# A change to a kernel

A Trainium2 kernel in Tile for eight cores. Each change is traced through the code before it is run; then its result is given, and at the end why.

## The inputs

From the reference program:

~~~python
kernel_name = 'mk_seq_postln_d1_jaxref_r8_d2a7df'
_drawn_inputs = setup_float32
def setup_float32(seed: int=0):
    np.random.seed(seed)
    _w = jnp.asarray
    def _L0_attn_setup():
        import jax, jax.numpy as jnp
        import numpy as np
        B, N, DIM = (2, 256, 128)
        H = 16
        HD = DIM // H
        key = jax.random.key(0)
        ks = jax.random.split(key, 4)
        x = jax.random.normal(ks[0], (B, N, DIM), dtype=jnp.float32)
        w_qkv = jax.random.normal(ks[1], (DIM, 3 * DIM), dtype=jnp.float32) / np.sqrt(DIM)
        w_proj = jax.random.normal(ks[2], (DIM, DIM), dtype=jnp.float32) / np.sqrt(DIM)
        b_proj = jax.random.normal(ks[3], (DIM,), dtype=jnp.float32) * 0.01
        return {'x': x, 'w_qkv': w_qkv, 'w_proj': w_proj, 'b_proj': b_proj}
    _L0_attn_in = _L0_attn_setup()
    def _L0_ffn_setup():
        import jax, jax.numpy as jnp
        import numpy as np
        D_MODEL = 128
        H_SHARED = 256
        H_ROUTED = 128
        N_EXPERTS = 8
        TOP_K = 2
        key = jax.random.key(0)
        ks = jax.random.split(key, 8)
        B, T = (2, 256)
        sc_d = 1.0 / np.sqrt(D_MODEL)
        sc_hs = 1.0 / np.sqrt(H_SHARED)
        sc_hr = 1.0 / np.sqrt(H_ROUTED)
        return {'x': jax.random.normal(ks[0], (B, T, D_MODEL), dtype=jnp.float32), 'router_w': jax.random.normal(ks[1], (N_EXPERTS, D_MODEL), dtype=jnp.float32) * sc_d, 'router_bias': jnp.zeros((N_EXPERTS,), dtype=jnp.float32), 'sw1': jax.random.normal(ks[2], (D_MODEL, H_SHARED), dtype=jnp.float32) * sc_d, 'sw3': jax.random.normal(ks[3], (D_MODEL, H_SHARED), dtype=jnp.float32) * sc_d, 'sw2': jax.random.normal(ks[4], (H_SHARED, D_MODEL), dtype=jnp.float32) * sc_hs, 'ew1': jax.random.normal(ks[5], (N_EXPERTS, D_MODEL, H_ROUTED), dtype=jnp.float32) * sc_d, 'ew2': jax.random.normal(ks[6], (N_EXPERTS, H_ROUTED, D_MODEL), dtype=jnp.float32) * sc_hr}
    _L0_ffn_in = _L0_ffn_setup()
    _d = {'L0_attn_x': _L0_attn_in['x'], 'L0_attn_w_qkv': _L0_attn_in['w_qkv'], 'L0_attn_w_proj': _L0_attn_in['w_proj'], 'L0_attn_b_proj': _L0_attn_in['b_proj'], 'L0_ffn_router_w': _L0_ffn_in['router_w'], 'L0_ffn_router_bias': _L0_ffn_in['router_bias'], 'L0_ffn_sw1': _L0_ffn_in['sw1'], 'L0_ffn_sw3': _L0_ffn_in['sw3'], 'L0_ffn_sw2': _L0_ffn_in['sw2'], 'L0_ffn_ew1': _L0_ffn_in['ew1'], 'L0_ffn_ew2': _L0_ffn_in['ew2']}
    _x0 = _d['L0_attn_x']
    _d['L0_attn_x'] = jax.random.normal(jax.random.fold_in(jax.random.key(0), 1), (8, 1024, 128), dtype=_x0.dtype)
    del _x0
    return _d
def setup_float32(seed=0):
    import zlib
    import numpy as np
    out = dict(_drawn_inputs(seed))
    spreads = {'L0_ffn_router_bias': (0.0, 0.1)}
    factors = {}
    for name, (base, spread) in spreads.items():
        noise = np.random.default_rng([zlib.crc32(name.encode()), seed]).standard_normal(out[name].shape)
        drawn = base * np.exp(spread * noise) if base else spread * noise
        out[name] = jnp.asarray(drawn.astype(out[name].dtype))
    for name, factor in factors.items():
        out[name] = (out[name] * factor).astype(out[name].dtype)
    return out
def setup_inputs():
    return {k: jnp.asarray(v).astype(jnp.bfloat16) for k, v in setup_float32(0).items()}
~~~

## The kernel

This version passes the check below. Lines that stand in the diff are not repeated here, as marked.

~~~python
import concourse.tile as tile
from concourse import bass, mybir
from concourse.masks import make_identity
from concourse.kernels.custom_comms.mesh import tile_mesh_allgather_device
# ... lines 5 to 19 stand in the diff
    nc = tc.nc
    out = outs[0]
# ... lines 22 to 44 stand in the diff
        nc.sync.dma_start(out=sw1[:], in_=ins["L0_ffn_sw1"][:, :])
        sw3 = cp.tile([128, 256], BF, name="sw3")
        nc.sync.dma_start(out=sw3[:], in_=ins["L0_ffn_sw3"][:, :])
        sw2 = cp.tile([128, 2, D], BF, name="sw2")
        nc.sync.dma_start(out=sw2[:], in_=ins["L0_ffn_sw2"].rearrange("(k p) d -> p k d", p=128))
        ew1 = cp.tile([128, E, 128], BF, name="ew1")
        nc.sync.dma_start(out=ew1[:], in_=ins["L0_ffn_ew1"].rearrange("e d h -> d e h"))
        ew2 = cp.tile([128, E, D], BF, name="ew2")
# ... lines 53 to 117 stand in the diff
                nc.vector.scalar_tensor_tensor(out=dst, in0=c[:], scalar=1.5, in1=dst, op0=OP.add, op1=OP.mult)
        def layernorm(dst, y, n):
            st = wp.tile([128, n, 6], F32, name="ln_st")
            mv = wp.tile([128, n, 2], F32, name="ln_mv")
            rs = wp.tile([128, n], F32, name="ln_rs")
            for t in range(n):
                nc.vector.bn_stats(out=st[:, t, :], in_=y[:, t, :])
            for t in range(n):
                nc.vector.bn_aggr(out=mv[:, t, :], in_=st[:, t, :])
            rsqrt(rs[:], mv[:, :, 1], n)
            for t in range(n):
                nc.vector.tensor_scalar(
# ... lines 130 to 312 stand in the diff
~~~

## The check

Each version is built for the chip and then run in the instruction-level simulator with its race detector on. The run must end, and the outputs must be finite and agree with the reference within bounds. A version can fail by a data race, a semaphore race, a deadlock, NaN or inf, wrong values, a read of memory that it has not written, or a refusal by the build. The simulator fills memory that was never written with NaN and refuses most reads of bytes that still belong to an earlier tile. Tile gives a tile its slot at its first write; tiles of one tag take their slots in the order in which the code first writes them, while other ready work may be reordered; a deadlock over slots is found when the kernel is built.

## Change 1, to the kernel above

~~~diff
--- before.py
+++ after.py
@@ -5,15 +5,23 @@
 BF = mybir.dt.bfloat16
 F32 = mybir.dt.float32
 I32 = mybir.dt.int32
+I16 = mybir.dt.int16
 ACTF = mybir.ActivationFunctionType
 OP = mybir.AluOpType
+ET = mybir.EngineType
 NT = 1024
 H = 16
 HD = 8
 D = 128
 E = 8
-SCALE = HD ** -0.5
-UPS = 3
+LOG2E = 1.4426950408889634
+LN2 = 0.6931471805599453
+QS = (HD ** -0.5) * LOG2E * 128.0
+ESC = LN2 / 128.0
+PA = 0.33203125
+PB = 0.66796875
+BLOCKS = [(0, 4), (4, 2), (6, 2)]
+NDVE = [[2, 8, 8, 8], [2, 2, 2, 2], [2, 2, 2, 0]]
 def input_shard_spec():
     return {"L0_attn_x": (("core_a", "core_b", "hbm"), None, None)}
 def kernel(tc, ins, outs):
@@ -22,23 +30,28 @@
     x = ins["L0_attn_x"]
     with (
         tc.sbuf_pool(name="const", bufs=1) as cp,
-        tc.sbuf_pool(name="pp", bufs=4) as pp,
+        tc.sbuf_pool(name="pp", bufs=8) as pp,
+        tc.sbuf_pool(name="dp", bufs=4) as dp,
         tc.sbuf_pool(name="work", bufs=2) as wp,
-        tc.psum_pool(name="ps", bufs=2) as ps,
+        tc.psum_pool(name="psa", bufs=2) as psa,
+        tc.psum_pool(name="psd", bufs=1) as psd,
         tc.psum_pool(name="pav", bufs=1) as pav,
-        tc.psum_pool(name="pm", bufs=1) as pm,
+        tc.psum_pool(name="pm", bufs=2) as pm,
+        tc.tile_pool(name="dr", bufs=2, space=bass.MemoryType.DRAM) as dr,
+        tc.manual_schedule(engines={ET.PE, ET.Activation}),
     ):
         X = cp.tile([128, 8, D], BF, name="X")
-        nc.sync.dma_start(out=X[:, 0:4, :], in_=x[0].rearrange("(p t) c -> p t c", t=8)[:, 0:4, :])
-        nc.scalar.dma_start(out=X[:, 4:8, :], in_=x[0].rearrange("(p t) c -> p t c", t=8)[:, 4:8, :])
+        xr = x[0].rearrange("(p t) c -> p t c", t=8)
         W = cp.tile([128, 384], BF, name="W")
-        nc.sync.dma_start(out=W[:], in_=ins["L0_attn_w_qkv"][:, :])
+        nc.sync.dma_start(out=X[:, 0:4, :], in_=xr[:, 0:4, :])
+        nc.scalar.dma_start(out=W[:], in_=ins["L0_attn_w_qkv"][:, :])
+        nc.sync.dma_start(out=X[:, 4:8, :], in_=xr[:, 4:8, :])
         rw8 = cp.tile([8, 128], BF, name="rw8")
         nc.sync.dma_start(out=rw8[:], in_=ins["L0_ffn_router_w"][:, :])
         rbias = cp.tile([128, 8], BF, name="rbias")
         nc.sync.dma_start(out=rbias[:], in_=ins["L0_ffn_router_bias"][:].unsqueeze(0).to_broadcast([128, 8]))
-        bproj = cp.tile([128, D], BF, name="bproj")
-        nc.sync.dma_start(out=bproj[:], in_=ins["L0_attn_b_proj"][:].unsqueeze(0).to_broadcast([128, D]))
+        bproj = cp.tile([1, D], BF, name="bproj")
+        nc.sync.dma_start(out=bproj[:], in_=ins["L0_attn_b_proj"][:].unsqueeze(0))
         Wp = cp.tile([128, D], BF, name="Wp")
         nc.sync.dma_start(out=Wp[:], in_=ins["L0_attn_w_proj"][:, :])
         sw1 = cp.tile([128, 256], BF, name="sw1")
@@ -53,65 +66,60 @@
         nc.sync.dma_start(out=ew2[:], in_=ins["L0_ffn_ew2"].rearrange("e h d -> h e d"))
         ident = cp.tile([128, 128], BF, name="ident")
         make_identity(nc, ident[:])
+        Wpad = cp.tile([128, 2, H, 32], BF, name="Wpad")
+        nc.vector.memset(Wpad[:], 0.0)
         identf = cp.tile([128, 128], F32, name="identf")
         make_identity(nc, identf[:])
-        Wpad = cp.tile([128, 2, H, 32], BF, name="Wpad")
-        nc.vector.memset(Wpad[:], 0.0)
-        Va = cp.tile([128, 8, H, 9], BF, name="Va")
-        nc.vector.memset(Va[:], 1.0)
+        ones1 = cp.tile([1, 128], BF, name="ones1")
+        nc.vector.memset(ones1[:], 1.0)
         magic = cp.tile([128, 4], I32, name="magic")
         nc.vector.memset(magic[:], 0x5F3759DF)
-        nc.vector.tensor_copy(
-            out=Wpad[:, :, :, 0:8],
-            in_=W[:, 0:256].rearrange("c (q h d) -> c q h d", q=2, h=H),
-        )
+        Va = cp.tile([128, 8, H, 32], BF, name="Va")
+        nc.gpsimd.memset(Va[:], 1.0)
+        VA = cp.tile([128, 8, H, 32], BF, name="VA")
+        VB = cp.tile([128, 8, H, 32], BF, name="VB")
+        nc.gpsimd.memset(VA[:], PA)
+        nc.gpsimd.memset(VB[:], PB)
         xT = cp.tile([128, 8, 128], BF, name="xT")
-        for hf in range(2):
-            xps = ps.tile([128, 4, 128], BF, name="xps", tag="s")
-            for t in range(4):
-                nc.tensor.transpose(xps[:, t, :], X[:, hf * 4 + t, :], ident[:])
-            nc.vector.tensor_copy(out=xT[:, hf * 4:hf * 4 + 4, :], in_=xps[:])
         xTf = xT[:].rearrange("c t p -> c (t p)")
         QT = cp.tile([128, 4, NT], BF, name="QT")
         KT = cp.tile([128, 4, NT], BF, name="KT")
-        def emit_qk(g, qk, half, pool, tag, eng):
-            dst = QT if qk == 0 else KT
+        def xpose(hf, eng):
+            xps = pm.tile([128, 4, 128], BF, name="xps", tag="m")
+            for t in range(4):
+                nc.tensor.transpose(xps[:, t, :], X[:, hf * 4 + t, :], ident[:])
+            if eng == "a":
+                nc.scalar.copy(xT[:, hf * 4:hf * 4 + 4, :], xps[:])
+            else:
+                nc.vector.tensor_copy(out=xT[:, hf * 4:hf * 4 + 4, :], in_=xps[:])
+        def emit_qk(g, qk, half, eng, pool=pm, tag="m"):
             p = pool.tile([128, 512], F32, name="qkps", tag=tag)
             lhs = Wpad[:, qk, 4 * g:4 * g + 4, :].rearrange("c j d -> c (j d)")
             nc.tensor.matmul(p[:], lhsT=lhs, rhs=xTf[:, half * 512:half * 512 + 512], start=True, stop=True)
-            o = dst[:, g, half * 512:half * 512 + 512]
+            o = (QT if qk == 0 else KT)[:, g, half * 512:half * 512 + 512]
+            sc = QS if qk == 0 else 1.0
             if eng == "a":
-                nc.scalar.copy(o, p[:])
+                nc.scalar.activation(out=o, in_=p[:], func=ACTF.Copy, scale=sc)
+            elif qk == 0:
+                nc.vector.tensor_scalar(out=o, in0=p[:], scalar1=sc, scalar2=None, op0=OP.mult)
             else:
                 nc.vector.tensor_copy(out=o, in_=p[:])
-        emit_qk(0, 0, 0, ps, "s", "v")
-        emit_qk(0, 1, 0, ps, "s", "a")
-        emit_qk(0, 1, 1, pav, "av", "v")
-        for hf in range(2):
+        def emit_v(hf):
             vps = pm.tile([128, 4, 128], F32, name="vps", tag="m")
             for t in range(4):
                 nc.tensor.matmul(vps[:, t, :], lhsT=xT[:, hf * 4 + t, :], rhs=W[:, 256:384], start=True, stop=True)
-            nc.vector.tensor_copy(
-                out=Va[:, hf * 4:hf * 4 + 4, :, 0:8],
-                in_=vps[:].rearrange("p t (h d) -> p t h d", h=H),
-            )
-        xb = cp.tile([128, 8, D], F32, name="xb")
-        nc.gpsimd.tensor_add(out=xb[:], in0=X[:], in1=bproj[:].unsqueeze(1).to_broadcast([128, 8, D]))
-        rwT = cp.tile([128, 8], F32, name="rwT")
-        rwp = pm.tile([128, 8], BF, name="rwp", tag="m")
-        nc.tensor.transpose(rwp[:], rw8[:], ident[0:8, 0:8])
-        nc.vector.tensor_copy(out=rwT[:], in_=rwp[:])
-        rbf = cp.tile([128, 8], F32, name="rbf")
-        nc.vector.tensor_copy(out=rbf[:], in_=rbias[:])
+            k = slice(hf * 4, hf * 4 + 4)
+            nc.vector.tensor_copy(out=Va[:, k, :, 0:8], in_=vps[:].rearrange("p t (h d) -> p t h d", h=H))
+            nc.gpsimd.tensor_scalar(out=VA[:, k, :, 0:8], in0=Va[:, k, :, 0:8], scalar1=PA, scalar2=1.0, op0=OP.mult, op1=OP.mult)
+            nc.gpsimd.tensor_scalar(out=VB[:, k, :, 0:8], in0=Va[:, k, :, 0:8], scalar1=PB, scalar2=1.0, op0=OP.mult, op1=OP.mult)
         O = cp.tile([128, 8, H, HD], BF, name="O")
-        EV = cp.tile([128, 8, 8, D], BF, name="EV")
         def rsqrt(dst, var, n):
             a = wp.tile([128, n], F32, name="rs_a")
             nc.vector.tensor_scalar(out=a[:], in0=var, scalar1=1e-5, scalar2=None, op0=OP.add)
             b = wp.tile([128, n], I32, name="rs_b")
             nc.vector.tensor_scalar(out=b[:], in0=a[:].bitcast(I32), scalar1=1, scalar2=None, op0=OP.logical_shift_right)
             nc.vector.tensor_tensor(out=dst.bitcast(I32), in0=magic[:, 0:n], in1=b[:], op=OP.subtract)
-            for _ in range(3):
+            for _ in range(2):
                 c = wp.tile([128, n], F32, name="rs_c")
                 nc.vector.tensor_tensor(out=c[:], in0=dst, in1=dst, op=OP.mult)
                 nc.vector.scalar_tensor_tensor(out=c[:], in0=c[:], scalar=-0.5, in1=a[:], op0=OP.mult, op1=OP.mult)
@@ -130,183 +138,296 @@
                     out=dst[:, t, :], in0=y[:, t, :], scalar1=mv[:, t, 0:1], scalar2=rs[:, t:t + 1],
                     op0=OP.subtract, op1=OP.mult,
                 )
-        def ffn(qb, tail):
-            T = 4
-            tok = slice(qb * T, qb * T + T)
+        def ffn(t0, T, mode):
+            N = T * 128
+            ds = lambda i: bass.ts(i, 128)
+            sx = str(T)
             def bank(shape, dt, name):
-                if tail:
-                    return ps.tile(shape, dt, name=name, tag="s")
                 return pm.tile(shape, dt, name=name, tag="m")
             atp = bank([128, T, 128], BF, "atp")
             for t in range(T):
-                nc.tensor.transpose(atp[:, t, :], O[:, qb * T + t, :, :].rearrange("p h d -> p (h d)"), ident[:])
-            aT = wp.tile([128, T, 128], BF, name="aT")
+                nc.tensor.transpose(atp[:, t, :], O[:, t0 + t, :, :].rearrange("p h d -> p (h d)"), ident[:])
+            aT = wp.tile([128, T, 128], BF, name="aT" + sx)
             nc.vector.tensor_copy(out=aT[:], in_=atp[:])
-            yield
+            yield 2
             yp = bank([128, T, D], F32, "yp")
             for t in range(T):
-                nc.tensor.matmul(yp[:, t, :], lhsT=aT[:, t, :], rhs=Wp[:], start=True, stop=True)
-            y = wp.tile([128, T, D], F32, name="y")
-            nc.vector.tensor_add(out=y[:], in0=yp[:], in1=xb[:, tok, :])
-            yield
-            y1 = wp.tile([128, T, D], F32, name="y1")
-            layernorm(y1, y, T)
-            yield
+                nc.tensor.matmul(yp[:, t, :], lhsT=ident[:], rhs=X[:, t0 + t, :], start=True, stop=False)
+                nc.tensor.matmul(yp[:, t, :], lhsT=ones1[:], rhs=bproj[:], start=False, stop=False)
+                nc.tensor.matmul(yp[:, t, :], lhsT=aT[:, t, :], rhs=Wp[:], start=False, stop=True)
+            y1 = wp.tile([128, T, D], F32, name="y1" + sx, bufs=1)
+            layernorm(y1, yp, T)
+            yield 5
             ytp = bank([128, T, 128], F32, "ytp")
             for t in range(T):
                 nc.tensor.transpose(ytp[:, t, :], y1[:, t, :], identf[:])
-            yT = wp.tile([128, T * 128], BF, name="yT")
-            nc.vector.tensor_copy(out=yT[:], in_=ytp[:].rearrange("d t p -> d (t p)"))
-            yTf = wp.tile([128, T, 128], F32, name="yTf")
-            if tail:
-                nc.scalar.copy(yTf[:], ytp[:])
+            yT = wp.tile([128, N], BF, name="yT" + sx, bufs=1)
+            yTf = wp.tile([128, T, 128], F32, name="yTf" + sx, bufs=1)
+            if mode == "tail":
+                nc.scalar.copy(yT[:], ytp[:].rearrange("d t p -> d (t p)"))
+                nc.vector.tensor_copy(out=yTf[:], in_=ytp[:])
             else:
                 nc.vector.tensor_copy(out=yTf[:], in_=ytp[:])
-            yield
+                nc.gpsimd.tensor_copy(out=yT[:], in_=yTf[:].rearrange("d t p -> d (t p)"))
+            yield 3
             rp = bank([128, T, E], F32, "rp")
             for t in range(T):
                 nc.tensor.matmul(rp[:, t, :], lhsT=yTf[:, t, :], rhs=rwT[:], start=True, stop=True)
-            th = wp.tile([128, T, E], F32, name="th")
+            yield 1
+            th = wp.tile([128, T, E], F32, name="th" + sx)
             nc.scalar.activation(out=th[:], in_=rp[:], func=ACTF.Tanh, scale=0.5)
-            s = wp.tile([128, T, E], F32, name="s")
+            s = wp.tile([128, T, E], F32, name="s" + sx)
             nc.vector.tensor_scalar(out=s[:], in0=th[:], scalar1=0.5, scalar2=0.5, op0=OP.mult, op1=OP.add)
-            sel = wp.tile([128, T, E], F32, name="sel")
+            sel = wp.tile([128, T, E], F32, name="sel" + sx)
             nc.vector.tensor_tensor(out=sel[:], in0=s[:], in1=rbf[:].unsqueeze(1).to_broadcast([128, T, E]), op=OP.add)
-            top = wp.tile([128, T, 8], F32, name="top")
+            top = wp.tile([128, T, 8], F32, name="top" + sx)
             for t in range(T):
                 nc.vector.max(out=top[:, t, :], in_=sel[:, t, :])
             nc.vector.memset(top[:, :, 2:8], -3.0e38)
-            rep = wp.tile([128, T, E], F32, name="rep")
+            rep = wp.tile([128, T, E], F32, name="rep" + sx)
             for t in range(T):
                 nc.vector.match_replace(out=rep[:, t, :], in_to_replace=top[:, t, :], in_values=sel[:, t, :], imm_value=-3.3e38)
-            mask = wp.tile([128, T, E], F32, name="mask")
+            mask = wp.tile([128, T, E], F32, name="mask" + sx)
             nc.vector.tensor_tensor(out=mask[:], in0=rep[:], in1=sel[:], op=OP.not_equal)
-            gs = wp.tile([128, T, E], F32, name="gs")
+            gs = wp.tile([128, T, E], F32, name="gs" + sx)
             nc.vector.tensor_tensor(out=gs[:], in0=mask[:], in1=s[:], op=OP.mult)
-            den = wp.tile([128, T], F32, name="den")
+            den = wp.tile([128, T], F32, name="den" + sx)
             nc.vector.tensor_reduce(out=den[:], in_=gs[:], axis=mybir.AxisListType.X, op=OP.add)
-            ok = wp.tile([128, T], F32, name="ok")
+            ok = wp.tile([128, T], F32, name="ok" + sx)
             nc.vector.tensor_scalar(out=ok[:], in0=den[:], scalar1=1e-9, scalar2=None, op0=OP.is_gt)
-            de = wp.tile([128, T], F32, name="de")
+            de = wp.tile([128, T], F32, name="de" + sx)
             nc.vector.tensor_scalar(out=de[:], in0=den[:], scalar1=1e-9, scalar2=None, op0=OP.add)
-            rc = wp.tile([128, T], F32, name="rc")
+            rc = wp.tile([128, T], F32, name="rc" + sx)
             nc.vector.reciprocal(out=rc[:], in_=de[:])
             nc.vector.tensor_tensor(out=rc[:], in0=rc[:], in1=ok[:], op=OP.mult)
-            hh = wp.tile([128, T], F32, name="hh")
+            hh = wp.tile([128, T], F32, name="hh" + sx)
             nc.vector.tensor_scalar(out=hh[:], in0=ok[:], scalar1=-0.5, scalar2=0.5, op0=OP.mult, op1=OP.add)
-            c1 = wp.tile([128, T, E], F32, name="c1")
+            c1 = wp.tile([128, T, E], F32, name="c1" + sx)
             nc.vector.tensor_tensor(out=c1[:], in0=gs[:], in1=rc[:].unsqueeze(2).to_broadcast([128, T, E]), op=OP.mult)
-            c2 = wp.tile([128, T, E], F32, name="c2")
+            c2 = wp.tile([128, T, E], F32, name="c2" + sx)
             nc.vector.tensor_tensor(out=c2[:], in0=mask[:], in1=hh[:].unsqueeze(2).to_broadcast([128, T, E]), op=OP.mult)
-            comb = wp.tile([128, T, E], BF, name="comb")
+            comb = wp.tile([128, T, E], BF, name="comb" + sx)
             nc.vector.tensor_tensor(out=comb[:], in0=c1[:], in1=c2[:], op=OP.add)
-            yield
-            G = wp.tile([128, E, T * 128], BF, name="G")
-            if tail:
-                for e0 in range(0, E, 3):
-                    n = min(3, E - e0)
-                    hp = ps.tile([128, n, 512], F32, name="hp", tag="s")
-                    for i in range(n):
+            SH = wp.tile([128, 2, N], BF, name="SH" + sx, bufs=1)
+            def shared(k):
+                ap_ = bank([128, N], F32, "ap_")
+                nc.tensor.matmul(ap_[:], lhsT=sw1[:, k * 128:k * 128 + 128], rhs=yT[:], start=True, stop=True)
+                bp = bank([128, N], F32, "bp")
+                nc.tensor.matmul(bp[:], lhsT=sw3[:, k * 128:k * 128 + 128], rhs=yT[:], start=True, stop=True)
+                yield 1
+                ta = wp.tile([128, N], F32, name="ta" + sx, bufs=1)
+                nc.scalar.activation(out=ta[:], in_=ap_[:], func=ACTF.Tanh, scale=0.5)
+                u = wp.tile([128, N], F32, name="u" + sx, bufs=1)
+                nc.vector.scalar_tensor_tensor(out=u[:], in0=ta[:], scalar=1.0, in1=ap_[:], op0=OP.add, op1=OP.mult)
+                nc.vector.scalar_tensor_tensor(out=SH[:, k, :], in0=u[:], scalar=0.5, in1=bp[:], op0=OP.mult, op1=OP.mult)
+                yield 3
+            G = wp.tile([128, E, N], BF, name="G" + sx, bufs=1)
+            GC = wp.tile([128, E, N], BF, name="GC" + sx, bufs=1)
+            per = 1024 // N
+            def gelus():
+                for e0 in range(0, E, per):
+                    hp = psa.tile([128, per, N], F32, name="hp" + sx, tag="s")
+                    for i in range(per):
                         nc.tensor.matmul(hp[:, i, :], lhsT=ew1[:, e0 + i, :], rhs=yT[:], start=True, stop=True)
-                    nc.scalar.activation(out=G[:, e0:e0 + n, :], in_=hp[:], func=ACTF.Gelu)
+                    nc.scalar.activation(out=G[:, e0:e0 + per, :], in_=hp[:], func=ACTF.Gelu)
+            if mode == "tail":
+                yield 0
+                gelus()
+            for k in range(2):
+                yield from shared(k)
+            if mode == "tail":
+                for e in range(E):
+                    cb = bank([128, T, 128], F32, "cb")
+                    for t in range(T):
+                        nc.tensor.matmul(cb[:, t, :], lhsT=comb[:, t, e:e + 1].to_broadcast([128, 128]), rhs=ident[:], start=True, stop=True)
+                    nc.vector.tensor_tensor(out=GC[:, e, :], in0=G[:, e, :], in1=cb[:].rearrange("m t p -> m (t p)"), op=OP.mult)
             else:
-                hS = wp.tile([128, E, T * 128], BF, name="hS", bufs=1)
+                ctp = bank([T * E, 128], BF, "ctp")
+                nc.tensor.transpose(ctp[:], comb[:].rearrange("p t e -> p (t e)"), ident[:])
+                cts = wp.tile([T * E, 128], BF, name="cts" + sx)
+                nc.vector.tensor_copy(out=cts[:], in_=ctp[:])
+                cbd = dr.tile([T * E, 128], BF, name="cbd" + sx)
+                nc.sync.dma_start(out=cbd[:], in_=cts[:])
+                cbs = wp.tile([128, T, E, 128], BF, name="cbs" + sx, bufs=1)
+                nc.sync.dma_start(out=cbs[:].rearrange("q t e p -> q (t e) p"), in_=cbd[:].unsqueeze(0).to_broadcast([128, T * E, 128]))
+                if mode == "late":
+                    yield "late"
+                else:
+                    yield 6
+                gelus()
                 for e in range(E):
-                    hp = bank([128, 512], F32, "hp")
-                    nc.tensor.matmul(hp[:], lhsT=ew1[:, e, :], rhs=yT[:], start=True, stop=True)
-                    nc.vector.tensor_copy(out=hS[:, e, :], in_=hp[:])
-                    yield
-            SH = wp.tile([128, 2, T * 128], BF, name="SH")
-            for k in range(2):
-                ap_ = bank([128, 512], F32, "ap_")
-                nc.tensor.matmul(ap_[:], lhsT=sw1[:, k * 128:k * 128 + 128], rhs=yT[:], start=True, stop=True)
-                ta = wp.tile([128, 512], F32, name="ta")
-                nc.scalar.activation(out=ta[:], in_=ap_[:], func=ACTF.Tanh, scale=0.5)
-                u = wp.tile([128, 512], F32, name="u")
-                nc.vector.scalar_tensor_tensor(out=u[:], in0=ta[:], scalar=1.0, in1=ap_[:], op0=OP.add, op1=OP.mult)
-                yield
-                bp = bank([128, 512], F32, "bp")
-                nc.tensor.matmul(bp[:], lhsT=sw3[:, k * 128:k * 128 + 128], rhs=yT[:], start=True, stop=True)
-                nc.vector.scalar_tensor_tensor(out=SH[:, k, :], in0=u[:], scalar=0.5, in1=bp[:], op0=OP.mult, op1=OP.mult)
-                yield
-            if not tail:
-                nc.scalar.activation(out=G[:], in_=hS[:], func=ACTF.Gelu)
-            GC = wp.tile([128, E, T * 128], BF, name="GC")
-            for e in range(E):
-                cb = bank([128, T, 128], F32, "cb")
-                for t in range(T):
-                    nc.tensor.matmul(cb[:, t, :], lhsT=comb[:, t, e:e + 1].to_broadcast([128, 128]), rhs=ident[:], start=True, stop=True)
-                nc.vector.tensor_tensor(out=GC[:, e, :], in0=G[:, e, :], in1=cb[:].rearrange("m t p -> m (t p)"), op=OP.mult)
-                yield
-            op_ = (pav.tile([128, T, D], F32, name="op_", tag="av") if tail else bank([128, T, D], F32, "op_"))
-            for t in range(T):
+                    eng = nc.gpsimd if e % 3 == 2 else nc.vector
+                    eng.tensor_tensor(out=GC[:, e, :].rearrange("h (t p) -> h t p", t=T), in0=G[:, e, :].rearrange("h (t p) -> h t p", t=T), in1=cbs[:, :, e, :], op=OP.mult)
+                yield 6
+            op_ = bank([128, T, D], F32, "op_")
+            for t in range(T):
+                nc.tensor.matmul(op_[:, t, :], lhsT=yT[:, ds(t)], rhs=ident[:], start=True, stop=False)
                 for k in range(2):
-                    nc.tensor.matmul(op_[:, t, :], lhsT=SH[:, k, t * 128:t * 128 + 128], rhs=sw2[:, k, :], start=(k == 0), stop=False)
+                    nc.tensor.matmul(op_[:, t, :], lhsT=SH[:, k, ds(t)], rhs=sw2[:, k, :], start=False, stop=False)
                 for e in range(E):
-                    nc.tensor.matmul(op_[:, t, :], lhsT=GC[:, e, t * 128:t * 128 + 128], rhs=ew2[:, e, :], start=False, stop=(e == E - 1))
-            z = wp.tile([128, T, D], F32, name="z")
-            nc.vector.tensor_add(out=z[:], in0=op_[:], in1=y1[:])
-            yield
-            zo = wp.tile([128, T, D], BF, name="zo")
-            layernorm(zo, z, T)
-            ev = wp.tile([128, 8, T * D], BF, name="ev")
+                    nc.tensor.matmul(op_[:, t, :], lhsT=GC[:, e, ds(t)], rhs=ew2[:, e, :], start=False, stop=(e == E - 1))
+            zo = wp.tile([128, T, D], BF, name="zo" + sx)
+            layernorm(zo, op_, T)
+            ev = wp.tile([128, 8, T * D], BF, name="ev" + sx, bufs=1)
             tile_mesh_allgather_device(
                 tc, ev[:], zo[:].rearrange("p t c -> p (t c)"), "R p f -> S p R f", replica_groups=[list(range(8))])
             nc.sync.dma_start(
-                out=out.rearrange("r (p t) c -> p r t c", t=8)[:, :, tok, :],
+                out=out.rearrange("r (p t) c -> p r t c", t=8)[:, :, t0:t0 + T, :],
                 in_=ev[:].rearrange("p r (t c) -> p r t c", t=T))
-            yield
-        units = [(qb, g, kt, j) for qb in range(2) for g in range(4) for kt in range(8) for j in range(4)]
-        steps = [units[i:i + UPS] for i in range(0, len(units), UPS)]
+            yield 0
+        steps = []
+        for b, (t0, T) in enumerate(BLOCKS):
+            r = 4 // T
+            for g in range(4):
+                slots = [(b, g, kg, j) for kg in range(8 // r) for j in range(4)]
+                nd = NDVE[b][g]
+                lim = len(slots) - 4
+                dv = set()
+                for i in range(nd):
+                    dv.add(int((i + 0.5) * lim / nd))
+                acts = [s for i, s in enumerate(slots) if i not in dv]
+                dves = [(i, s) for i, s in enumerate(slots) if i in dv]
+                assert len(acts) % 2 == 0
+                for i in range(0, len(acts), 2):
+                    pos = slots.index(acts[i + 1])
+                    dd = []
+                    while dves and dves[0][0] <= pos:
+                        dd.append(dves.pop(0)[1])
+                    steps.append(dict(b=b, g=g, acts=acts[i:i + 2], dves=dd, last=(i + 2 >= len(acts))))
+                assert not dves
+        NS = len(steps)
         S = {}
+        def score(dst, slot):
+            b, g, kg, j = slot
+            t0, T = BLOCKS[b]
+            r, w = 4 // T, T * 128
+            R = slice(32 * j, 32 * j + 32)
+            for kk in range(r):
+                kt = kg * r + kk
+                nc.tensor.matmul(
+                    dst[:, kk * w:kk * w + w], lhsT=KT[R, g, kt * 128:kt * 128 + 128],
+                    rhs=QT[R, g, t0 * 128:t0 * 128 + w], start=True, stop=True)
         def scores(i):
-            st = steps[i]
-            t = ps.tile([128, UPS, 512], F32, name="sc", tag="s")
-            for u, (qb, g, kt, j) in enumerate(st):
-                nc.tensor.matmul(
-                    t[:, u, :], lhsT=KT[32 * j:32 * j + 32, g, kt * 128:kt * 128 + 128],
-                    rhs=QT[32 * j:32 * j + 32, g, qb * 512:qb * 512 + 512], start=True, stop=True)
+            t = psa.tile([128, 2, 512], F32, name="sc", tag="s")
+            for u, slot in enumerate(steps[i]["acts"]):
+                score(t[:, u, :], slot)
             S[i] = t
-        avt = [None]
-        def av(i, P):
-            for u, (qb, g, kt, j) in enumerate(steps[i]):
-                h = 4 * g + j
-                if kt == 0 and j == 0:
-                    avt[0] = pav.tile([128, 4, 4, 9], F32, name="avt", tag="av")
-                A = avt[0]
-                for qt in range(4):
+            SD[i] = []
+            for slot in steps[i]["dves"]:
+                td = psd.tile([128, 512], F32, name="sd", tag="d")
+                score(td[:], slot)
+                SD[i].append(td)
+        SD = {}
+        avt = {}
+        cnt = {}
+        def av(slot, rhs_list):
+            b, g, kg, j = slot
+            t0, T = BLOCKS[b]
+            r, w = 4 // T, T * 128
+            if (b, g) not in avt:
+                avt[(b, g)] = pav.tile([128, 512], F32, name="avt", tag="av")
+            A = avt[(b, g)]
+            h = 4 * g + j
+            for kk in range(r):
+                kt = kg * r + kk
+                c = cnt.get((b, g, j), 0)
+                cnt[(b, g, j)] = c + 1
+                for n, (V, P) in enumerate(rhs_list):
                     nc.tensor.matmul(
-                        A[:, qt, j, :], lhsT=P[:, u, qt * 128:qt * 128 + 128], rhs=Va[:, kt, h, :],
-                        start=(kt == 0 and j == 0 and qt == 0), stop=(kt == 7), skip_group_check=True)
-                if kt == 7 and j == 3:
-                    rec = wp.tile([128, 4, 4, 1], F32, name="rec")
-                    nc.vector.reciprocal(out=rec[:], in_=A[:, :, :, 8:9])
-                    nc.vector.tensor_tensor(
-                        out=O[:, qb * 4:qb * 4 + 4, 4 * g:4 * g + 4, :], in0=A[:, :, :, 0:8],
-                        in1=rec[:].to_broadcast([128, 4, 4, 8]), op=OP.mult)
-        pend = []
-        for g in range(1, 4):
-            pend += [(g, 0, 0), (g, 1, 0), (g, 1, 1)]
-        pend += [(g, 0, 1) for g in range(4)]
-        gen = None
+                        A[32 * j:32 * j + 32, 0:w], lhsT=V[:, kt, h, :], rhs=P[:, kk * w:kk * w + w],
+                        start=(c == 0 and n == 0), stop=(c == 7 and n == len(rhs_list) - 1),
+                        tile_position=(0, 32 * j))
+        def finish_group(b, g):
+            t0, T = BLOCKS[b]
+            w = T * 128
+            A = avt.pop((b, g))
+            As = wp.tile([128, 512], BF, name="As")
+            nc.vector.tensor_copy(out=As[:, 0:w], in_=A[:, 0:w])
+            return As
+        def finish_group2(b, g, As):
+            t0, T = BLOCKS[b]
+            tp = pm.tile([128, T, 4, 32], BF, name="tp", tag="m")
+            for t in range(T):
+                nc.tensor.transpose(tp[:, t, :, :].rearrange("p j d -> p (j d)"), As[:, t * 128:t * 128 + 128], ident[:])
+            rec = wp.tile([128, T, 4, 1], F32, name="rec" + str(T))
+            nc.vector.reciprocal(out=rec[:], in_=tp[:, :, :, 8:9])
+            nc.vector.tensor_tensor(
+                out=O[:, t0:t0 + T, 4 * g:4 * g + 4, :], in0=tp[:, :, :, 0:8],
+                in1=rec[:].to_broadcast([128, T, 4, 8]), op=OP.mult)
+        xpose(0, "v")
+        nc.vector.tensor_copy(
+            out=Wpad[:, :, :, 0:8],
+            in_=W[:, 0:256].rearrange("c (q h d) -> c q h d", q=2, h=H),
+        )
+        emit_qk(0, 0, 0, "v", psd, "d")
+        emit_qk(0, 1, 0, "a", pav, "av")
         scores(0)
         scores(1)
-        for i in range(len(steps)):
+        xpose(1, "v")
+        emit_v(0)
+        emit_qk(0, 1, 1, "v")
+        pend = [lambda: emit_v(1)]
+        for g in range(1, 4):
+            for a in ((0, 0), (1, 0), (1, 1)):
+                pend.append(lambda g=g, a=a: emit_qk(g, a[0], a[1], "v"))
+        for g in range(4):
+            pend.append(lambda g=g: emit_qk(g, 0, 1, "v"))
+        rwT = cp.tile([128, 8], F32, name="rwT")
+        rbf = cp.tile([128, 8], F32, name="rbf")
+        def misc_setup():
+            rwp = pm.tile([128, 8], BF, name="rwp", tag="m")
+            nc.tensor.transpose(rwp[:], rw8[:], ident[0:8, 0:8])
+            nc.vector.tensor_copy(out=rwT[:], in_=rwp[:])
+            nc.vector.tensor_copy(out=rbf[:], in_=rbias[:])
+        pend.append(misc_setup)
+        avq = []
+        gens = []
+        wait = 0
+        fin = []
+        for i in range(NS):
             st = steps[i]
-            n = len(st)
-            P = pp.tile([128, UPS, 512], BF, name="P")
-            nc.scalar.activation(out=P[:, 0:n, :], in_=S.pop(i)[:, 0:n, :], func=ACTF.Exp, scale=SCALE)
-            if i + 2 < len(steps):
+            P = pp.tile([128, 2, 512], BF, name="P")
+            nc.scalar.activation(out=P[:], in_=S.pop(i)[:], func=ACTF.Exp, scale=ESC)
+            for u, slot in enumerate(st["acts"]):
+                avq.append((i + 1, slot, [(Va, P[:, u, :])]))
+            for slot, td in zip(st["dves"], SD.pop(i)):
+                ib = dp.tile([128, 512], I16, name="ib")
+                nc.vector.tensor_scalar(out=ib[:], in0=td[:], scalar1=16256.0, scalar2=0.0, op0=OP.add, op1=OP.max)
+                mb = dp.tile([128, 512], I16, name="mb")
+                nc.vector.tensor_scalar(out=mb[:], in0=ib[:], scalar1=0x7F, scalar2=0x3F80, op0=OP.bitwise_and, op1=OP.bitwise_or)
+                eb = dp.tile([128, 512], I16, name="eb")
+                nc.vector.tensor_scalar(out=eb[:], in0=ib[:], scalar1=0x7F80, scalar2=None, op0=OP.bitwise_and)
+                em = dp.tile([128, 512], BF, name="em")
+                nc.vector.tensor_tensor(out=em[:], in0=ib[:].bitcast(BF), in1=mb[:].bitcast(BF), op=OP.mult)
+                avq.append((i + 4, slot, [(VA, em), (VB, eb[:].bitcast(BF))]))
+            if i + 2 < NS:
                 scores(i + 2)
             if pend:
-                g, qk, hf = pend.pop(0)
-                emit_qk(g, qk, hf, pm, "m", "v")
-            elif gen is not None:
-                next(gen, None)
-            av(i, P)
-            if gen is None and st[-1][0] == 1:
-                gen = ffn(0, False)
-        for _ in gen:
+                pend.pop(0)()
+            if st["last"] or i % 2 == 1:
+                flush = st["last"]
+                rest = []
+                for item in avq:
+                    if flush or item[0] <= i + 1:
+                        av(item[1], item[2])
+                    else:
+                        rest.append(item)
+                avq[:] = rest
+            if st["last"]:
+                fin.append((i + 2, st["b"], st["g"], finish_group(st["b"], st["g"])))
+            while fin and (fin[0][0] <= i or i == NS - 1):
+                _, b, g, As = fin.pop(0)
+                finish_group2(b, g, As)
+                if g == 3 and b < 2:
+                    gens.append([i + 3, ffn(BLOCKS[b][0], BLOCKS[b][1], "mid" if b == 0 else "late")])
+            if gens and gens[0][0] != "late" and gens[0][0] <= i:
+                n = next(gens[0][1], None)
+                if n is None:
+                    gens.pop(0)
+                else:
+                    gens[0][0] = n if n == "late" else i + n
+        for _, gen in gens:
+            for _ in gen:
+                pass
+        for _ in ffn(BLOCKS[2][0], BLOCKS[2][1], "tail"):
             pass
-        for _ in ffn(1, True):
-            pass
~~~

### Trace

1. Hunks in order.
- Constants: `I16`, `ET`, `QS`, `ESC`, `PA`, `PB`, `BLOCKS` and `NDVE` arrive; `SCALE` and `UPS` go.
- Pools: `psa` (2 slots), `psd` (1), `pav` (1), `pm` (2), SBUF `pp` (8) and `dp` (4), a DRAM pool `dr`, and `tc.manual_schedule(engines={ET.PE, ET.Activation})`.
- Loads: `X` and `W` reordered; `bproj` becomes `[1, D]`.
- Set-up: `ones1`; `Va`, `VA`, `VB` of 32 columns per head; `xpose`, `emit_qk`, `emit_v`; `rsqrt` runs two Newton trips.
- `ffn(t0, T, mode)`: residuals are added by matmul, the gate is broadcast through DRAM for "mid" and "late", and `hp` takes tag "s".
- Attention: steps of two Act slots plus DVE slots, transposed AV output, `finish_group` and `finish_group2`, and a main loop that interleaves generators.

2. PSUM space. `sc` `[128,2,512]` F32 is 4 KiB, two banks; two slots make 4. `sd` is 1, `avt` 1, and `pm` 2 slots of one bank. The total is 8 of 8 banks. `hp` is `per * N = 1024` fp32, also two banks. It fits.

3. Step lists. Block 0, g=0: 32 slots, 2 DVE slots at int(7.0)=7 and int(21.0)=21, 30 Act slots, 15 steps. g=1..3: 8 DVE slots at 1,5,8,12,15,19,22,26, 24 Act slots, 12 steps each, so block 0 has 51. Block 1: 16 slots, DVE at 3 and 9, 7 steps per group, 28. Block 2: 7+7+7+8=29. `NS` is 108. Both asserts hold: the Act counts are even, and `lim` keeps the DVE slots before the last Act pair.

4. Are Q, K and V ready before use? `emit_qk(0,0,0)`, `(0,1,0)` and `xpose(0)` precede `scores(0)`, which uses kt 0 only. K half 1 is emitted before the loop. `pend` has 1+9+4+1=15 entries, one per trip: g=1 is complete at i=3 while its scores begin at i=13. `emit_v(1)` runs at i=0 and kt=4 is met at about step 8. `rwT` is set at i=14, and its first reader comes far later. All closed.

5. DVE exponential. The scores carry 128·log2e, so `ib` holds bf16 bits 2^e(1+m). `mb` is 1+m and `eb` is 2^e. The sum PA·2^e(1+m)² + PB·2^e is 2^e at m=0 and 1.996·2^e at m=1. The ones columns of `VA` and `VB` carry the same PA and PB, so numerator and denominator agree. Each bitwise instruction stays in int16. The values are sound.

6. AV accumulation. The output is `A[32*j:32*j+32, 0:w]` with `tile_position=(0, 32*j)`, so head j owns quadrant j. `start=(c == 0 and n == 0)` comes once per head, since `cnt` reaches 8 in both T=4 (8 trips) and T=2 (4 trips of r=2). The Trainium skill's PSUM page makes a zero region one bank by the written quadrants, so head 1's start does not clear head 0's bits. The row tile is the same for all four. Score matmuls do use different row tiles, but each `t[:, u, :]` is its own bank, and for r=2 both halves of a bank share j. No collision.

7. `yp` and `op_`: each t opens with start and closes before the next t starts in the same bank. Clearing the bits leaves finished data alone. Sound.

8. Operands. VectorE instructions read at most one PSUM tensor: `u` with `ap_`, `SH` with `bp`, `rec` with `tp`. The printed `nc.gpsimd` calls touch only `Va`, `VA`, `VB`, `yT`, `yTf`, `G`, `cbs` and `GC`, all SBUF. The columns of `Va` that V does not fill hold the memset value. `As` is read only below `w`. Nothing is unwritten.

9. Tag "d", one slot: is a second `sd` stuck? Its PE write waits for the `ib` read of the previous `td`, a VectorE instruction whose needs are that `td` and a `dp` slot. `em` slots are freed by AV. Before the flush of trip i, AV has been emitted for DVE steps up to about i-5, so some four or five are open, against four `ib` slots and four `em` slots behind them. The newest `ib` needs only the `em` four back to be written, and that one's slot comes from eight back. No cycle.

10. Tag "m", two slots: `shared` holds `ap_` and `bp` across `yield 1`, and a `tp` may follow. It waits for `u` and `SH`, which need `ta` on Activation. Ahead of `ta` there is only that trip's Exp, whose scores were written two trips earlier. This closes.

11. Tag "s", two slots, is next. In trip i the order is the Exp of `S.pop(i)`, then `scores(i + 2)`, then AV, then `next(gens[0][1], None)`. After `scores(i + 2)` the two slots hold the scores of i+1 and i+2. Does a generator take "s" inside the loop?

12. Block 0's last step is 50, `finish_group2` runs at 52, and the generator starts at 55. The yields 2,5,3,1,1,3,1,3,6 give trips 57,62,65,66,67,70,71,74,80. At i=80, below 107, mode "mid" calls `gelus()`. Its `hp = psa.tile([128, per, N], ..., tag="s")` is first written there, when the slots hold the scores of steps 81 and 82.

13. Who frees a slot? First the Exp of step 81, which reads `S[81]` and is emitted in trip 81. The first Gelu, `nc.scalar.activation(out=G[:, e0:e0 + per, :], in_=hp[:], func=ACTF.Gelu)`, is emitted in trip 80. Both are on Activation, which `tc.manual_schedule` names. If those engines keep the written order, Exp 81 stands behind Gelu 0, Gelu 0 waits for the `hp` matmul, and that matmul waits for Exp 81. That is a closed cycle.

14. Could a reorder break it? If Activation could be reordered, Exp 81 is ready and could go first, and the cycle vanishes. The printed lines do not define `manual_schedule`. Its name, and the hand-placed delays `i + 1` and `i + 4` in `avq`, point to written order on PE and Activation.

15. Other modes. "late" yields first at 88+2+5+3+1+1+3+1+3=107, then parks, and its `gelus()` runs after the loop, when no scores are held. The tail likewise runs after the loop. Only "mid" meets the cycle.

16. Weighing. Values, banks, space and first writes close. The one open fault is the slot cycle at trip 80 over `psa` tag "s": certain if Activation keeps its written order, absent if it may be reordered. The finely balanced `NDVE` and yields leave some doubt that the order is strict. The forecast is a deadlock found when the kernel is built.

Verdict before the run: it deadlocks (chance of passing: 42 in 100).

### Result

The version deadlocked.

~~~text
concourse.bass_interp.DeadlockException: Deadlock detected!
Tile hp4_1601 (needed by I-1602, InstMatmult from kernel.py::231) is waiting for a slot of tag 's' of pool 'psa' (bufs=2); all of that tag's slots are held by sc_1570, sc_1590.
If the tiles on a line above must be live at the same time, raise bufs= for their tag or give some of them another tag.
Core 0, ins I-1603, InstMatmult from kernel.py::231 deadlocked waiting for instruction I-1602, InstMatmult from kernel.py::231 to start in instruction I-1603
Core 0, ins I-1604, InstActivation from kernel.py::232 deadlocked waiting for instruction I-1603, InstMatmult from kernel.py::231 to complete in instruction I-1604
Core 0, ins I-1604, InstActivation from kernel.py::232 deadlocked waiting for instruction I-1602, InstMatmult from kernel.py::231 to complete in instruction I-1604
Core 0, ins I-1606, InstMatmult from kernel.py::231 deadlocked waiting for instruction I-1603, InstMatmult from kernel.py::231 to start in instruction I-1606
Core 0, ins I-1608, InstActivation from kernel.py::232 deadlocked waiting for instruction I-1602, InstMa
~~~

## Trying a fix

Steps 12 and 13 already found this fault. The message names it: `hp4_1601` waits for a slot of tag 's' of `psa`, and both are held by `sc_1570` and `sc_1590`. Mode "mid" needs PSUM that frees without a later Exp; tag "m" supplies it, one bank per expert.

~~~diff
--- before.py
+++ after.py
@@ -224,8 +224,11 @@
             G = wp.tile([128, E, N], BF, name="G" + sx, bufs=1)
             GC = wp.tile([128, E, N], BF, name="GC" + sx, bufs=1)
-            per = 1024 // N
+            per = 1 if mode == "mid" else 1024 // N
             def gelus():
                 for e0 in range(0, E, per):
-                    hp = psa.tile([128, per, N], F32, name="hp" + sx, tag="s")
+                    if mode == "mid":
+                        hp = bank([128, per, N], F32, "hpm")
+                    else:
+                        hp = psa.tile([128, per, N], F32, name="hp" + sx, tag="s")
                     for i in range(per):
                         nc.tensor.matmul(hp[:, i, :], lhsT=ew1[:, e0 + i, :], rhs=yT[:], start=True, stop=True)
~~~

In trip 80 each `hpm` is 512 fp32, one bank, and waits only for a VectorE read of an earlier tag "m" tile or for a Gelu already written on Activation. The slots of "s" then pass only between scores until the loop ends, and PSUM stays at 8 banks. The risk left is a fault that the deadlock hid: the DVE exponential's accuracy, the gate's trip through DRAM, or the reuse of the T=2 `ev` buffer by two gathers. Chance of passing: 72 in 100.

The patched version passed the check.

The run confirms that the slot cycle is gone and that the risks in the forecast did not fail the check; the patched version was not run on a chip. The patch cures the fault for the check. "mid" gives up two experts per Gelu: eight of 512 columns replace four of 1024, and the score slots no longer serve it. Writing each holder's reader before the next "s" tile should break the cycle too.

## Why change 1 failed

A prefetched slot frees only after its tile's last use, here its reader. On an engine kept in written order, a newcomer that needs the slot must not have its own reader written ahead of that one. The rule follows from a slot being held until its tile's last use, and from that written order. That `tc.manual_schedule` keeps written order is likely, its definition not being printed. Before the change, the in-loop path used `hp = bank([128, 512], F32, "hp")` on tag "m", away from the score slots.

On a chip. The build stops while the instructions are being ordered, so no program exists and nothing reaches a chip.

The trace in hindsight. The forecast was right, and by the real cause: steps 11 to 13 decided it.

Step 9 is false at "The newest `ib` needs only the `em` four back to be written": reusing an `ib` slot also waits for that older tile's `eb` read, which `em` does not imply. Its conclusion is not contradicted, since the patched version keeps those lines and passes.

Recounted: 15+12+12+12=51, 28, 29, `NS` 108; the generator yields reach 80. These hold.

Step 14 rested on a guess about `manual_schedule`; the result settles that no reorder broke the cycle. The message names no trip, so trip 80 stays a hand count. No second fault showed.

To carry over. When an interleaved generator takes a tile of a tag whose every slot is already prefetched by the main loop, check whether the reader that frees a slot, or anything that reader needs, is written behind the newcomer's write or the newcomer's own reader on an engine kept in written order.
